# A change to a kernel

A Trainium2 kernel in Tile. Each change is traced through the code before it is run; then its result is given, and at the end why.

## The inputs

From the reference program:

~~~python
kernel_name = 'mk_gnn_ffn_d2_gnn_r16_3b7cc6'
~~~

The reference program's inputs, by name, type and shape:

~~~text
x: float32 [6250, 256]
src: int32 [100000]
dst: int32 [100000]
edge_type_16: int32 [100000]
edge_weight1: float32 [100000, 1]
L0_gnn_W: float32 [256, 8, 32]
L0_gnn_att_src: float32 [8, 32]
L0_gnn_att_dst: float32 [8, 32]
L0_gnn_bias: float32 [256]
L0_ffn_router_w: float32 [32, 256]
L0_ffn_router_b: float32 [32]
L0_ffn_W1: float32 [32, 256, 64]
L0_ffn_b1: float32 [32, 64]
L0_ffn_W2: float32 [32, 64, 256]
L0_ffn_b2: float32 [32, 256]
L1_gnn_weight: float32 [16, 256, 256]
L1_ffn_Wr: float32 [256, 8]
L1_ffn_br: float32 [8]
L1_ffn_W1: float32 [8, 256, 512]
L1_ffn_b1: float32 [8, 512]
L1_ffn_W2: float32 [8, 512, 256]
L1_ffn_b2: float32 [8, 256]
L1_ffn_gamma: float32 [256]
L1_ffn_beta: float32 [256]
~~~

## The kernel

This version passes the check below. Parts that the changes do not touch are left out, as marked.

~~~python
import itertools
import math
from contextlib import ExitStack
import concourse.bass as bass
import concourse.tile as tile
from concourse import mybir
from concourse.bass import ds
from concourse.masks import make_identity
from concourse._compat import with_exitstack
F32 = mybir.dt.float32
I32 = mybir.dt.int32
AF = mybir.ActivationFunctionType
# ... lines 13 to 17 left out
PSUM = bass.MemoryType.PSUM
DRAM = bass.MemoryType.DRAM
P = 128
D = 256
KC = D // P
HEADS = 8
# ... lines 24 to 28 left out
Q = 4
# ... lines 30 to 68 left out
):
    nc = tc.nc
    N = x.shape[0]
    NG = src.shape[0]
# ... lines 73 to 75 left out
    HA = D + HEADS
    HW = HA + HEADS
    RING = 16
    CHUNKS = [(0, 6), (6, 22), (22, NT)]
    blocks = [(t, min(4, NT - 1 - t), P) for t in range(0, NT - 1, 4)]
    blocks.append((NT - 1, 1, TAIL))
# ... lines 82 to 86 left out
    dram = ctx.enter_context(tc.tile_pool(name="dram", bufs=1, space=DRAM))
# ... lines 88 to 137 left out
    class Chunk:
        def __init__(self, a, b, x_sort=None):
            self.a, self.b, self.nt = a, b, b - a
            self.xt = (min(N, b * P) - a * P + E1 * (P - 1)) // P
            self.x_sort, self.sorted, self.free, self.taken = x_sort, False, lambda: True, []
            if x_sort is None:
                self.x_sort = dram.tile([self.xt * P, 2 * D], F32, name=f"x_sort{a}_{b}")
            self.y_sort = dram.tile([self.xt * P, D], F32, name=f"y_sort{a}_{b}")
    largest = max(CHUNKS, key=lambda c: min(N, c[1] * P) - c[0] * P)
    chunks = [Chunk(*largest)]
    chunks = [chunks[0] if c == largest else Chunk(*c, x_sort=chunks[0].x_sort) for c in CHUNKS]
# ... lines 149 to 177 left out
        nc.vector.tensor_scalar(o, off, float(P), None, op0=ALU.is_lt)
# ... lines 179 to 183 left out
    with tc.tile_pool(name="prep", bufs=1) as prep, tc.tile_pool(name="prep_p", bufs=1, space=PSUM) as prep_p:
# ... lines 185 to 291 left out
    with tc.tile_pool(name="ga", bufs=2) as pa, tc.tile_pool(name="ga1", bufs=1) as pa1, \
            tc.tile_pool(name="ga_p", bufs=2, space=PSUM) as pp:
# ... lines 294 to 304 left out
        nc.vector.tensor_scalar(wa[:, :, HA:HW], wa[:, :, D:HA], NEG_SLOPE, None, op0=ALU.mult)
        mx = pa1.tile([P, 2 * HEADS], F32, name="mx")
        nc.vector.memset(mx, -3e38)
        for t0, n, r in blocks:
# ... lines 309 to 312 left out
            xT = transpose_block(pp, pa, lambda j: x0[:r, j, :], n, r, 2)
            hb = pa.tile([P, 4, HW], F32, name="hb")
            for j in range(n):
                ph = pp.tile([P, D + 3 * HEADS], F32, name="ph")
# ... lines 317 to 321 left out
                nc.vector.tensor_tensor(mx[:r, :HEADS], ph[:r, D:HA], mx[:r, :HEADS], ALU.max)
                nc.vector.scalar_tensor_tensor(mx[:r, HEADS:], ph[:r, D:HA], -1.0, mx[:r, HEADS:],
                                               op0=ALU.mult, op1=ALU.max)
            node_dma(nc.scalar, hb, H_tab, t0, n, r, True)
        pm = pp.tile([2 * HEADS, P], F32, name="pm", bufs=1)
# ... lines 327 to 329 left out
        pb = bcast_row(pp, pa1, mc, 2 * HEADS, "amax")
# ... lines 331 to 340 left out
    class Group:
# ... lines 342 to 367 left out
        def block(self, ring=False):
            b = self.bk[0:1, 0:1] if self.dynamic else meta[0:1, int(ring), self.g : self.g + 1]
            return nc.values_load(b, engines=(DVE,), min_val=0, max_val=RING - 1 if ring else NT - 1,
# ... lines 371 to 378 left out
        def onehot(self, weighted):
            n = P if self.dynamic else QW
            oh = self.pool.tile([P, T, n], F32, name="oh")
            column = lambda a: a.rearrange("p (t o) -> p t o", o=1).to_broadcast([P, T, n])
            nc.vector.tensor_tensor(oh, iota[:, None, :n].to_broadcast([P, T, n]), column(self.rl), ALU.is_equal)
            if weighted:
                nc.vector.tensor_tensor(oh, oh, column(self.w), ALU.mult)
            return oh
        def load_dst(self):
            n = GE if self.dynamic else QT * P
            self.db = self.pool.tile([P, n], I32, name="db", bufs=1 if self.dynamic else 2)
            if self.dynamic:
                nc.sync.dma_start(self.db, dst_rows[ds(self.g, 1), :].to_broadcast([P, GE]))
                return
            for q in range(Q):
                nc.scalar.dma_start(self.db[q * QW : (q + 1) * QW, :],
                                    bass.AP(tensor=dst.tensor, offset=dst.offset + self.g * GE + q * n,
                                            ap=[[0, QW], [1, n]]))
        def load_terms(self, aw):
            for q in range(Q):
                r = nc.values_load(qlo[0:1, q, self.g : self.g + 1], engines=(SP,), min_val=0, max_val=N - 1,
                                   skip_runtime_bounds_check_because="at most N - 1 by the minimum")
                nc.sync.dma_start(aw[q * QW : (q + 1) * QW, q, :], ad_tab[ds(r, QW), :])
            self.aw = aw
        def onehot_t(self):
            n = T if self.dynamic else QT
            oT = self.pool.tile([P, n, P], F32, name="oT")
            node = self.win(2) if self.dynamic else qnode[:, self.g : self.g + 1]
            nc.scalar.activation(oT, self.db.rearrange("p (t e) -> p t e", t=n), AF.Abs, bias=node, scale=-1.0)
            nc.scalar.activation(oT, oT, AF.Relu, bias=ones[:, 0:1], scale=-1.0)
            return oT
# ... lines 410 to 414 left out
        def quarters(self, psum, oh, vals, width):
            ps = psum.tile([P, 512], F32, name="qagg")
            for u in range(QT):
                for q in range(Q):
                    t = q * QT + u
                    nc.tensor.matmul(ps[q * QW : (q + 1) * QW, :width], lhsT=oh[:, t, :], rhs=vals[:, t, :width],
                                     start=u == 0, stop=u == QT - 1)
            return ps
        def leave(self, ps, width):
            qs = self.pool.tile([P, width], F32, name="qs")
            nc.scalar.copy(qs, ps[:, :width])
            pl = self.pool.tile([P, P], F32, name="pl")
            nc.vector.tensor_scalar(pl, iota, qrow[:, self.g : self.g + 1], None, op0=ALU.is_equal)
            return qs, pl
        def place(self, psum, parts, width):
            qs, pl = parts
            ps = psum.tile([P, 512], F32, name="agg")
            nc.tensor.matmul(ps[:, :width], lhsT=pl, rhs=qs, start=True, stop=True)
            return ps
        def add(self, ps, width, acc, ring=False):
            b = self.block(ring)
            for w in range(2):
                a = acc[:, ds(b + w, 1), :width].rearrange("p o c -> p (o c)")
                nc.vector.scalar_tensor_tensor(a, ps[:, :width], self.win(w), a, op0=ALU.mult, op1=ALU.add)
    def gat_rows(gr):
        return gr.gather(H_tab[:, :], gr.idx0, HW, "hs", 1 if gr.dynamic else 4)
    def gat_dest(gr):
        oT = gr.onehot_t()
        if not gr.dynamic:
            return oT, gr.aw
        b = gr.block()
        aw = gr.pool.tile([P, 2 * HEADS], F32, name="aw")
        nc.vector.tensor_scalar(aw, adsh[:, ds(b, 1), :].rearrange("p o c -> p (o c)"), gr.win(0), None, op0=ALU.mult)
        nc.vector.scalar_tensor_tensor(aw, adsh[:, ds(b + 1, 1), :].rearrange("p o c -> p (o c)"), gr.win(1), aw,
                                       op0=ALU.mult, op1=ALU.add)
        return oT, aw
    def gat_pick(gr, parts, psum):
        oT, aw = parts
        pq = psum.tile([P, 512], F32, name="pe")
        ex = pq[:, T * 2 * HEADS : T * 3 * HEADS].rearrange("p (t h) -> p t h", t=T)
        if gr.dynamic:
            pe = pq[:, : T * 2 * HEADS].rearrange("p (t h) -> p t h", t=T)
            for t in range(T):
                nc.tensor.matmul(pe[:, t, :], lhsT=oT[:, t, :], rhs=aw, start=True, stop=True)
            return pe, ex
        w = Q * 2 * HEADS
        for u in range(QT):
            nc.tensor.matmul(pq[:, u * w : (u + 1) * w], lhsT=oT[:, u, :], rhs=aw.rearrange("p q h -> p (q h)"),
                             start=True, stop=True)
        return pq[:, : QT * w].rearrange("p (u q h) -> p q u h", u=QT, q=Q), ex
    def gat_terms(gr, hs, dest):
        pe, ex = dest
        z = gr.pool.tile([P, T, 2 * HEADS], F32, name="z")
        split = (lambda a: a) if gr.dynamic else (lambda a: a.rearrange("p (q u) h -> p q u h", u=QT))
        nc.vector.tensor_tensor(split(z), split(hs[:, :, D:]), pe, ALU.add)
        dz = gr.pool.tile([P, T, HEADS], F32, name="dz")
        nc.vector.tensor_tensor(dz, z[:, :, :HEADS], z[:, :, HEADS:], ALU.max)
        if gr.dynamic or gr.g == NG - 1:
            nc.vector.tensor_scalar_min(dz, dz, 0.0)
        nc.scalar.activation(ex, dz, AF.Exp)
        nc.scalar.copy(hs[:, :, D:HA], ex)
    def gat_scale(hs, dest):
        hv = hs[:, :, :D].rearrange("p t (h d) -> p t h d", h=HEADS)
        pv = dest[1].rearrange("p t (h o) -> p t h o", o=1)
        nc.vector.tensor_tensor(hv, hv, pv.to_broadcast([P, T, HEADS, HD]), ALU.mult)
    def gat_whole(gr, psum, acc):
        hs = gat_rows(gr)
        gr.load_dst()
        dest = gat_pick(gr, gat_dest(gr), psum)
        gat_terms(gr, hs, dest)
        gat_scale(hs, dest)
        gr.add(gr.mult(psum, gr.onehot(False), hs, HA), HA, acc)
    def rgcn_rows(gr):
        return gr.gather(T_tab.rearrange("n r o -> (n r) o"), gr.idx1, D, "ts", 1 if gr.dynamic else 4)
    def rgcn_whole(gr, psum, acc):
        hs = rgcn_rows(gr)
        gr.add(gr.mult(psum, gr.onehot(True), hs, D), D, acc)
    def group_windows(pool, body):
        with tc.For_i(0, NG, 1) as g:
            gr = Group(pool, g, True)
# ... lines 495 to 504 left out
    def own_max(gr, psum):
        hs = gr.gather(H_tab[:, :], gr.idx0, HW, "hs", 1)
        gr.load_dst()
        oT = gr.onehot_t()
        b = gr.block()
        mk = gr.pool.tile([P, T * P], F32, name="mk")
        nc.vector.tensor_scalar(mk, oT.rearrange("p t e -> p (t e)"), 1.0, BIG, op0=ALU.subtract, op1=ALU.mult)
# ... lines 512 to 527 left out
    with tc.If(flag(1) > 0):
        with tc.tile_pool(name="own", bufs=1) as po, tc.tile_pool(name="own_p", bufs=2, space=PSUM) as pp:
            nc.vector.memset(mt, -BIG)
            group_windows(po, lambda gr: own_max(gr, pp))
    with tc.tile_pool(name="sh", bufs=1) as ph:
# ... lines 533 to 539 left out
        nc.sync.dma_start(ad_tab.rearrange("(b p) h -> p b h", p=P), adsh)
    es_mt.close()
    class Flow:
        def __init__(self, es, bufs, psum_bufs):
            self.open, self.bufs = 0, 1
            self.ready = False
            enter = lambda name, **kw: es.enter_context(tc.tile_pool(name=name, **kw))
            self.c, self.rt = enter("fl_c", bufs=1), enter("fl_r", bufs=bufs)
            self.ex, self.tp = enter("fl_x", bufs=2), enter("fl_t", bufs=2)
            self.pt = enter("fl_pt", bufs=1, space=PSUM)
            self.pb = enter("fl_pb", bufs=psum_bufs, space=PSUM)
            self.wr = self.c.tile([P, KC, NREL, D], F32, name="wr")
            self.gb = self.c.tile([P, D], F32, name="gb")
            self.rwT = self.c.tile([P, KC, E1], F32, name="rwT")
            self.rb = self.c.tile([P, E1], F32, name="rb")
            self.ecol = self.c.tile([P, E1], F32, name="ecol")
            self.before = self.c.tile([P, P], F32, name="before")
            self.hid = [self.c.tile([H1 + 1, 2, P], F32, name=f"hid{i}") for i in range(2)]
        def consts(self, zero):
            yield
            nc.vector.tensor_scalar(self.ecol, iota[:, :E1], float(-E1), None, op0=ALU.add)
            nc.vector.tensor_scalar(self.before, iota[:, :P], pcol[:, 0:1], None, op0=ALU.is_gt)
            for h in self.hid:
                nc.vector.memset(h[H1 : H1 + 1, :, :], 1.0)
            nc.sync.dma_start(self.gb, row_bcast(gat_bias, D))
            nc.sync.dma_start(self.rb, row_bcast(router_b, E1))
            rw = self.rt.tile([E1, D], F32, name="xs2", bufs=4)
            nc.sync.dma_start(rw, router_w)
            zr = self.rt.tile([P, 2 * D], F32, name="xs2", bufs=4)
            nc.vector.memset(zr, 0.0)
            pr = self.pb.tile([P, 512], F32, name="pb")
            for k in range(KC):
                nc.tensor.transpose(pr[:, k * E1 : (k + 1) * E1], rw[:, k * P : (k + 1) * P], ident[:E1, :E1])
            nc.vector.tensor_copy(self.rwT, pr[:, : KC * E1].rearrange("p (k e) -> p k e", k=KC))
            nc.sync.dma_start(w_tab.rearrange("e p w -> p e w"), zr[:, None, : B1C + 4].to_broadcast([P, E1, B1C + 4]))
            for k in range(KC):
                nc.sync.dma_start(w_tab[:, :, k * H1 : (k + 1) * H1], f1_w1[:, k * P : (k + 1) * P, :])
            nc.sync.dma_start(w_tab[:, :H1, W2C:B1C], f1_w2)
            nc.sync.dma_start(w_tab[:, H1, W2C:B1C], f1_b2)
            nc.sync.dma_start(w_tab[:, :H1, B1C], f1_b1)
            yield
            for c in range(zero.shape[0] // P):
                nc.sync.dma_start(zero[c * P : (c + 1) * P, :], zr)
                if c % 4 == 3:
                    yield
            self.ready = True
            for r in range(NREL):
                nc.sync.dma_start(self.wr[:, :, r, :], rel_w[r].rearrange("(k p) o -> p k o", p=P))
                if r % 2 == 1:
                    yield
        def norm(self, pool, get, put, n, r, tag, scalar):
            mv, rs = ln_stats(pool, get, n, r, tag)
            yield
            if scalar:
                nb = pool.tile([P, 4], F32, name="nb" + tag)
                nc.vector.scalar_tensor_tensor(nb[:r, :n], mv[:r, :n, 0], -1.0, rs[:r, :n], op0=ALU.mult, op1=ALU.mult)
            for j in range(n):
                if scalar:
                    nc.scalar.activation(put(j), get(j), AF.Identity, bias=nb[:r, j : j + 1], scale=rs[:r, j : j + 1])
                else:
                    nc.vector.tensor_scalar(put(j), get(j), mv[:r, j, 0:1], rs[:r, j : j + 1],
                                            op0=ALU.subtract, op1=ALU.mult)
        def take(self, ck, sums, ready):
            pool = self.rt
            for t0, n, r in steps_of(ck.a, ck.b, 4):
                while self.open == self.bufs:
                    yield None
                self.open += 1
                xr = pool.tile([P, 4, 2 * D], F32, name="xr", bufs=1)
                node_dma(nc.sync, xr[:, :, :D], x, t0, n, r, False)
                while not ready(t0 + n):
                    yield None
                blk = sums.block(t0, n, r)
                den = pool.tile([P, 4, HEADS], F32, name="den")
                nc.vector.tensor_scalar_max(den[:r, :n, :], blk[:, :, D:], 1e-36)
                nc.vector.reciprocal(den[:r, :n, :], den[:r, :n, :])
                o = xr[:r, :n, D:]
                for j in range(n):
                    nc.vector.tensor_tensor(
                        o[:, j, :].rearrange("p (h d) -> p h d", h=HEADS),
# ... lines 620 to 634 stand in the diff
            run = pool.tile([P, E1], F32, name="run", bufs=nch)
            nc.vector.memset(run, 0.0)
            me = pool.tile([P, ck.nt], F32, name="me", bufs=nch)
            nc.vector.memset(me, float(-E1))
            rsl = pool.tile([P, ck.nt], F32, name="rsl", bufs=nch)
            for i, (t0, n, r) in enumerate(steps_of(ck.a, ck.b, 4)):
                while len(ck.taken) <= i:
                    yield None
                xr = ck.taken[i]
                xT = pool.tile([P, KC, 4 * P], F32, name="xT", bufs=1)
                nn = (n - 1) * P + r
                for k in range(KC):
                    pt = self.pt.tile([P, 512], F32, name="pt") if k == 0 else self.pb.tile([P, 512], F32, name="pb")
# ... lines 648 to 653 stand in the diff
                    for k in range(KC):
                        nc.tensor.matmul(pl[:r, j * E1 : (j + 1) * E1], lhsT=xT[:, k, j * P : j * P + r],
                                         rhs=self.rwT[:, k, :], start=k == 0, stop=k == KC - 1)
                lg = pool.tile([P, 4, E1], F32, name="lg")
                nc.vector.tensor_tensor(lg[:r, :n, :], pl[:r, : n * E1].rearrange("p (n e) -> p n e", n=n),
                                        self.rb[:r, None, :].to_broadcast([r, n, E1]), ALU.add)
                mxl = pool.tile([P, 4, 1], F32, name="mxl")
                nc.vector.tensor_reduce(mxl[:r, :n, :], lg[:r, :n, :], AX.X, ALU.max)
                eq = pool.tile([P, 4, E1], F32, name="eq", bufs=1)
                nc.vector.tensor_tensor(eq[:r, :n, :], lg[:r, :n, :], mxl[:r, :n, :].to_broadcast([r, n, E1]),
                                        ALU.is_equal)
                eb = self.ecol[:r, None, :].to_broadcast([r, n, E1])
                nc.vector.tensor_tensor(eq[:r, :n, :], eq[:r, :n, :], eb, ALU.mult)
                mer = me[:r, t0 - a : t0 - a + n].rearrange("p (n o) -> p n o", o=1)
                nc.vector.tensor_reduce(mer, eq[:r, :n, :], AX.X, ALU.min)
                oe = pool.tile([P, 4, E1], F32, name="oe", bufs=1)
                if r < P:
                    nc.vector.memset(oe, 0.0)
                nc.vector.tensor_tensor(oe[:r, :n, :], mer.to_broadcast([r, n, E1]), eb, ALU.is_equal)
                yield 2.0, 1.7
                pk = self.pb.tile([P, 512], F32, name="pb")
                w = n * E1
                nc.tensor.matmul(pk[:, :w], lhsT=self.before, rhs=oe[:, :n, :], start=True, stop=True)
                nc.tensor.matmul(pk[:, w : 2 * w], lhsT=ones, rhs=oe[:, :n, :], start=True, stop=True)
                rj = pool.tile([P, 4, E1], F32, name="rj", bufs=1)
                for j in range(n):
                    nc.vector.tensor_tensor(rj[:, j, :], pk[:, j * E1 : (j + 1) * E1], run, ALU.add)
                    nc.vector.tensor_tensor(run, pk[:, w + j * E1 : w + (j + 1) * E1], run, ALU.add)
# ... lines 682 to 688 stand in the diff
            ci, ti, tn = row("ci", I32), row("ti", I32), row("tn")
            nc.vector.tensor_scalar(ci, run, float(P - 1), None, op0=ALU.add)
            nc.vector.tensor_single_scalar(ti, ci, 7, op=ALU.arith_shift_right)
            nc.vector.tensor_copy(tn, ti)
            up = tn
            for i in range(5):
                nx = row(f"up{i}")
                w = 1 << i
                nc.vector.tensor_copy(nx[:, :w], up[:, :w])
                nc.vector.tensor_add(nx[:, w:], up[:, w:], up[:, : E1 - w])
                up = nx
            off = row("off")
            nc.vector.tensor_sub(off, up, tn)
            nc.vector.tensor_scalar(off, off, float(P), None, op0=ALU.mult)
            yield 0, 3.0
            slf = pool.tile([P, ck.nt], F32, name="slf", bufs=nch)
            for q0 in range(0, ck.nt, 4):
                n = min(4, ck.nt - q0)
                so = pool.tile([P, 4, E1], F32, name="lg")
                nc.vector.tensor_tensor(so[:, :n, :], me[:, q0 : q0 + n].rearrange("p (n o) -> p n o", o=1)
                                        .to_broadcast([P, n, E1]), self.ecol[:, None, :].to_broadcast([P, n, E1]),
                                        ALU.is_equal)
                nc.vector.tensor_tensor(so[:, :n, :], so[:, :n, :], off[:, None, :].to_broadcast([P, n, E1]), ALU.mult)
                nc.vector.tensor_reduce(slf[:, q0 : q0 + n].rearrange("p (n o) -> p n o", o=1), so[:, :n, :], AX.X, ALU.add)
            nc.vector.tensor_tensor(slf, slf, rsl, ALU.add)
            ck.slot = pool.tile([P, ck.nt], I32, name="slot", bufs=nch)
            nc.vector.tensor_copy(ck.slot, slf)
            le = row("le")
            nc.vector.tensor_scalar(le, up, pcol[:, 0:1], None, op0=ALU.is_le)
            cnt = pool.tile([P, 1], F32, name="cnt", bufs=1)
            nc.vector.tensor_reduce(cnt, le, AX.X, ALU.add)
            while not (ck.free() and self.ready):
                yield None
            def rows(j):
                r = P if a + j < NT - 1 else TAIL
                xs2 = pool.tile([P, 2 * D], F32, name="xs2", bufs=4)
                node_dma(nc.sync, xs2[:, None, :], x1_tab, a + j, 1, r, False)
                return r, xs2
            ahead = [rows(j) for j in range(min(3, ck.nt))]
            yield 0, 3.4
            pc = self.pb.tile([P, 512], F32, name="pb")
            nc.tensor.matmul(pc[0:1, :P], lhsT=cnt, rhs=ident, start=True, stop=True)
            ck.xe = pool.tile([1, ck.xt], I32, name="xe", bufs=nch)
            nc.vector.tensor_scalar_min(ck.xe, pc[0:1, : ck.xt], float(E1 - 1))
            for j in range(ck.nt):
                r, xs2 = ahead.pop(0)
                nc.gpsimd.indirect_dma_start(
                    out=ck.x_sort[:, :], out_offset=bass.IndirectOffsetOnAxis(ap=ck.slot[:r, j : j + 1], axis=0),
# ... lines 737 to 762 stand in the diff
                    ph = self.pb.tile([P, 512], F32, name="pb")
                    hid = lv["hid"] = self.hid[s % 2]
                    for j in range(n):
                        for k in range(KC):
                            nc.tensor.matmul(ph[:H1, j * P : (j + 1) * P], lhsT=lv["w"][j][:, k * H1 : (k + 1) * H1],
                                             rhs=xT[:, k, j * P : (j + 1) * P], start=k == 0, stop=k == KC - 1)
                    for j in range(n):
                        nc.scalar.activation(hid[:H1, j, :], ph[:H1, j * P : (j + 1) * P], AF.Relu,
                                             bias=lv["w"][j][:H1, B1C : B1C + 1])
                if 2 <= s < np_ + 2:
                    lv = live[s - 2]
                    c, n, xs = lv["c"], lv["n"], lv["xs"]
                    pt = self.pt.tile([P, 4 * P], F32, name="pt")
                    for k in range(KC):
                        for j in range(n):
                            nc.tensor.transpose(pt[:, (k * 2 + j) * P : (k * 2 + j + 1) * P], xs[:, j, D + k * P : D + (k + 1) * P], ident)
                    xT = lv["xT"] = pool.tile([P, KC, 2 * P], F32, name="xTe")
                    nc.scalar.copy(xT[:, :, : n * P], pt.rearrange("p (k c) -> p k c", k=KC)[:, :, : n * P])
                if 2 <= s < np_ + 2:
                    lv = live[s - 2]
                    for j in range(lv["n"]):
                        w = pool.tile([P, B1C + 4], F32, name="w", bufs=6)
                        nc.sync.dma_start(w, w_tab[ds(lv["e"][j], 1)].rearrange("o p w -> (o p) w"))
                        lv["w"].append(w)
                if s < np_:
                    c, n = pairs[s]
                    lv = live[s] = {"c": c, "n": n, "e": [], "w": []}
                    xs = lv["xs"] = pool.tile([P, 2, 2 * D], F32, name="xs", bufs=5)
                    nc.sync.dma_start(xs[:, :n, :], xs_rows[:, c : c + n, :])
                    for j in range(n):
# ... lines 793 to 798 stand in the diff
            self.after(ck)
        def products(self, ck):
            pool = self.tp
            bl = steps_of(ck.a, ck.b, 2)
            live = {}
            def fetch(i):
                t0, n, r = bl[i]
                yg = pool.tile([P, 2, D], F32, name="yg", bufs=2)
                for j in range(n):
                    q = t0 - ck.a + j
                    nc.gpsimd.indirect_dma_start(
                        out=yg[:r, j, :], out_offset=None, in_=ck.y_sort[:, :],
                        in_offset=bass.IndirectOffsetOnAxis(ap=ck.slot[:r, q : q + 1], axis=0))
                node_dma(nc.sync, yg, x2_tab, t0, n, r, True)
                live[i] = [yg, None, None]
            def norm(i):
                t0, n, r = bl[i]
                yg = live[i][0]
                xl = pool.tile([P, 2, D], F32, name="xl2")
                live[i][1] = xl
                return self.norm(pool, lambda j: yg[:r, j, :], lambda j: xl[:r, j, :], n, r, "t", True)
            def transpose(i):
                t0, n, r = bl[i]
                xl = live[i][1]
                pt = self.pt.tile([P, 4 * P], F32, name="pt")
                xT = pool.tile([P, KC, 2 * P], F32, name="xTt")
                nn = (n - 1) * P + r
                for k in range(KC):
                    for j in range(n):
                        nc.tensor.transpose(pt[:, (k * 2 + j) * P : (k * 2 + j) * P + r], xl[:r, j, k * P : (k + 1) * P],
# ... lines 829 to 843 stand in the diff
                nm = None
                for j in range(n):
                    for h in range(NREL // 4):
                        for q in range(2):
                            tr = pool.tile([P, 2, D], F32, name="tr", bufs=3)
                            q0 = 4 * h + 2 * q
                            pr = self.pb.tile([P, 512], F32, name="pb")
                            for k in range(KC):
                                nc.tensor.matmul(pr[:r, :], lhsT=xT[:, k, j * P : j * P + r],
                                                 rhs=self.wr[:, k, q0 : q0 + 2, :], start=k == 0, stop=k == KC - 1)
                            o2 = tr[:r].rearrange("p q o -> p (q o)")
                            nc.scalar.copy(o2, pr[:r, :])
                            if u == 0 and i + 2 < len(bl):
                                fetch(i + 2)
                            if u in (2, 4) and i + 1 < len(bl):
                                nm = norm(i + 1) if nm is None else nm
                                next(nm, None)
                            if u == 6 and i + 1 < len(bl):
                                transpose(i + 1)
                            u += 1
                            for lo, hi in row_parts(r):
                                b = (t0 + j) * P
                                nc.sync.dma_start(T_tab[b + lo : b + hi, q0 : q0 + 2, :], tr[lo:hi])
                            yield 1.9, 0.2
                del live[i]
    class Ring:
        def __init__(self, tile_):
            self.t, self.drained = tile_, 0
        def block(self, t0, n, r):
            s0 = t0 % RING
            if s0 == 0 and t0:
                nc.vector.tensor_tensor(self.t[:, 0, :], self.t[:, 0, :], self.t[:, RING, :], ALU.add)
                nc.vector.memset(self.t[:, RING, :], 0.0)
            return self.t[:r, s0 : s0 + n, :]
        def clear(self, t0, n):
            nc.vector.memset(self.t[:, t0 % RING : t0 % RING + n, :], 0.0)
            self.drained = t0 + n
    class Sums:
        def __init__(self, tile_):
            self.t = tile_
        def block(self, t0, n, r):
            return self.t[:r, t0 : t0 + n, :]
        def clear(self, t0, n):
            pass
    drained = []
    with ExitStack() as es_flow:
        flow = Flow(es_flow, 2, 3)
        es = ExitStack()
        pg = es.enter_context(tc.tile_pool(name="ge", bufs=2))
        pr1 = es.enter_context(tc.tile_pool(name="ge1", bufs=1))
        pp = es.enter_context(tc.tile_pool(name="ge_p", bufs=2, space=PSUM))
        pi = es.enter_context(tc.tile_pool(name="ge_i", bufs=1, space=PSUM))
        aws = [pr1.tile([P, Q, 2 * HEADS], F32, name=f"aw{i}") for i in range(3)]
        for a in aws:
            nc.vector.memset(a, 0.0)
        ring = Ring(pr1.tile([P, RING + 1, HA], F32, name="ring"))
        nc.vector.memset(ring.t, 0.0)
        done = [-1]
        def ready(tiles):
            return done[0] >= min(NG - 1, tiles * P * NG // N + 1)
        flow.after = lambda ck: tails.append(flow.products(ck))
        for before_ck, ck in zip([None] + chunks, chunks):
            ck.free = lambda c=before_ck: c is None or c.sorted
        takes = [flow.take(ck, ring, ready) for ck in chunks]
        for ck in chunks:
            ck.taken = []
        routes = [flow.route(ck) for ck in chunks]
        runs, tails = [], []
        def step(kind):
            q = (takes, routes, runs, tails)[kind]
            while q:
                c = next(q[0], -1)
                if c == -1:
                    q.pop(0)
                    if kind == 1:
                        runs.append(flow.experts(chunks[len(chunks) - len(q) - 1]))
                    continue
                return c
            return None
        left = [0.0, 0.0]
        def fill(pe, dve, limits):
            left[:] = min(left[0], 0) + pe, min(left[1], 0) + dve
            any_ = False
            for kind, limit in enumerate(limits):
                for _ in range(limit):
                    if left[0] <= 0 or (kind < 3 and left[1] <= 0):
                        break
                    c = step(kind)
                    if c is None:
                        break
# ... lines 934 to 976 stand in the diff
        need = fg.tile([1, 2, NG], F32, name="need")
        g0 = 0
        for g in range(1, NG + 1):
            if g == NG or drained[g] != drained[g0]:
                nc.vector.memset(need[:, 0, g0:g], float(drained[g0] * P))
                nc.vector.memset(need[:, 1, g0:g], float((drained[g0] + RING - 1) * P))
                g0 = g
        nc.vector.tensor_tensor(need[:, 0, :], need[:, 0, :], lob[0:1, :], ALU.is_gt)
        nc.vector.tensor_tensor(need[:, 1, :], need[:, 1, :], lob[0:1, :], ALU.is_le)
        nc.vector.tensor_tensor(need[:, 0, :], need[:, 0, :], need[:, 1, :], ALU.max)
        bad = fg.tile([1, 2], F32, name="bad")
        nc.vector.tensor_reduce(bad[:, 0:1], need[:, 0, :], AX.X, ALU.max)
        nc.vector.tensor_copy(bad[:, 1:2], flags[:, 0:1])
        nc.vector.tensor_tensor(bad[:, 0:1], bad[:, 0:1], bad[:, 1:2], ALU.max)
        nc.vector.tensor_copy(flags[:, 2:3], bad[:, 0:1])
    with tc.If(flag(2) > 0):
        with tc.tile_pool(name="gr", bufs=1) as pg, tc.tile_pool(name="gr_p", bufs=1, space=PSUM) as pp:
            nc.vector.memset(acc, 0.0)
            group_windows(pg, lambda gr: gat_whole(gr, pp, acc))
        with ExitStack() as es_flow:
            flow = Flow(es_flow, 1, 2)
            for _ in flow.consts(whole.x_sort):
                pass
            flow.after = lambda ck: None
            taking, routing = flow.take(whole, Sums(acc), lambda t: True), flow.route(whole)
            while next(routing, -1) != -1:
                next(taking, -1)
            for w in (flow.experts(whole), flow.products(whole)):
                for _ in w:
                    pass
    def x2_rows():
        nc.vector.memset(acc[:, NT - 1 :, :], 0.0)
        for t0, n, r in blocks:
            node_dma(nc.sync, acc[:, t0 : t0 + n, :D], x2_tab, t0, n, r, False)
    x2_rows()
    with tc.tile_pool(name="re", bufs=2) as pg, tc.tile_pool(name="re_p", bufs=3, space=PSUM) as pp:
        groups = [Group(pg, g, False) for g in range(NG)]
        last = None
        for g in range(NG + 1):
            if g < NG:
                hs = rgcn_rows(groups[g])
                ps = groups[g].quarters(pp, groups[g].onehot(True), hs, D)
            if last is not None:
                groups[g - 1].add(groups[g - 1].place(pp, groups[g - 1].leave(last, D), D), D, acc)
            last = ps
    with tc.If(flag(0) > 0):
        with tc.tile_pool(name="rr", bufs=1) as pg, tc.tile_pool(name="rr_p", bufs=2, space=PSUM) as pp:
            x2_rows()
            group_windows(pg, lambda gr: rgcn_whole(gr, pp, acc))
    NFC = F2 // P
    with tc.tile_pool(name="f2c", bufs=1) as pc, tc.tile_pool(name="f2", bufs=2) as pf:
        xn = pc.tile([P, NT, D], F32, name="xn")
        wrt = pc.tile([P, KC, E2], F32, name="wrt")
        nc.sync.dma_start(wrt, f2_wr.rearrange("(k p) e -> p k e", p=P))
        br = pc.tile([P, E2], F32, name="br")
        nc.sync.dma_start(br, row_bcast(f2_br, E2))
        gm = pc.tile([P, D], F32, name="gm")
        nc.sync.dma_start(gm, row_bcast(gamma, D))
        bt = pc.tile([P, D], F32, name="bt")
        nc.sync.dma_start(bt, row_bcast(beta, D))
        we1 = pc.tile([P, 2, KC, F2], F32, name="we1")
        we2 = pc.tile([P, 2, NFC, D], F32, name="we2")
        be1 = pc.tile([P, 2, NFC], F32, name="be1")
        be2 = pc.tile([P, 2, D], F32, name="be2")
        cb = pc.tile([P, D], F32, name="cb")
        with tc.tile_pool(name="f2r_p", bufs=1, space=PSUM) as pp:
            psm = [pp.tile([P, 1], F32, name=f"psm{k}") for k in range(KC)]
            for t0, n, r in blocks:
                ln_block(pf, lambda j: acc[:r, t0 + j, :D], lambda j: xn[:r, t0 + j, :], n, r, "r")
                for j in range(n):
                    for k in range(KC):
                        nc.tensor.matmul(psm[k], lhsT=xn[:r, t0 + j, k * P : (k + 1) * P], rhs=ones[:r, 0:1],
                                         start=t0 + j == 0, stop=t0 + j == NT - 1)
            mean = pc.tile([P, KC], F32, name="mean")
            for k in range(KC):
                nc.vector.tensor_scalar(mean[:, k : k + 1], psm[k], 1.0 / N, None, op0=ALU.mult)
            plg = pp.tile([P, E2], F32, name="plg")
            for k in range(KC):
                nc.tensor.matmul(plg, lhsT=mean[:, k : k + 1].to_broadcast([P, P]), rhs=wrt[:, k, :],
                                 start=k == 0, stop=k == KC - 1)
            small = itertools.count()
            def row(w=E2):
                return pc.tile([P, w], F32, name=f"s{next(small)}")
# ... lines 1060 to 1098 left out
            for i in range(2):
                e = e01[:, i : i + 1]
                for base, per, parts in ((0, D, KC), (KC, F2, NFC)):
                    ef = row(1)
                    nc.vector.scalar_tensor_tensor(ef, e, float(per), pcol[:, 0:1], op0=ALU.mult, op1=ALU.add)
                    for c in range(parts):
# ... lines 1105 to 1121 left out
        with tc.tile_pool(name="f2_t", bufs=2, space=PSUM) as pt, tc.tile_pool(name="f2_h", bufs=3, space=PSUM) as phd, \
                tc.tile_pool(name="f2_o", bufs=3, space=PSUM) as pot:
# ... lines 1124 to 1154 left out
def kernel(**inputs):
# ... lines 1156 to 1160 left out
    for name in _INS:
# ... lines 1162 to 1167 left out
        args.append(nc.dram_tensor(f"in_{name}_dram", a.shape, mybir.dt.from_np(a.dtype), kind="ExternalInput").ap())
    shape = inputs["x"].shape
    args.append(nc.dram_tensor("out_0_dram", shape, F32, kind="ExternalOutput").ap())
# ... lines 1171 to 1174 left out
~~~

## The check

Each version is built for the chip and then run in the instruction-level simulator with its race detector on. The run must end, and the outputs must be finite and agree with the reference within bounds. A version can fail by a data race, a semaphore race, a deadlock, NaN or inf, wrong values, a read of memory that it has not written, or a refusal by the build. The simulator fills memory that was never written with NaN and refuses most reads of bytes that still belong to an earlier tile. Tile gives a tile its slot at its first write; tiles of one tag take their slots in the order in which the code first writes them, while other ready work may be reordered; a deadlock over slots is found when the kernel is built.

## Change 1, to the kernel above

~~~diff
--- before.py
+++ after.py
@@ -620,15 +620,14 @@
                         blk[:, j, :D].rearrange("p (h d) -> p h d", h=HEADS),
                         den[:r, j, :].rearrange("p (h o) -> p h o", o=1).to_broadcast([r, HEADS, HD]), ALU.mult)
                 sums.clear(t0, n)
-                yield 0, 3.5
                 nc.vector.tensor_tensor(o, o, self.gb[:r, None, :].to_broadcast([r, n, D]), ALU.add)
                 nc.vector.scalar_tensor_tensor(xr[:r, :n, :D], o, 0.0, xr[:r, :n, :D], op0=ALU.max, op1=ALU.add)
-                yield 0, 2.4
+                yield 0, 5.9
                 for _ in self.norm(pool, lambda j: xr[:r, j, :D], lambda j: xr[:r, j, D:], n, r, "f", True):
                     yield 0, 2.6
+                yield 0, 0.3
                 node_dma(nc.sync, xr, x1_tab, t0, n, r, True)
                 ck.taken.append(xr)
-                yield 0, 0.3
         def route(self, ck):
             pool, a = self.rt, ck.a
             nch = len(chunks)
@@ -648,6 +647,7 @@
                     for j in range(n):
                         nc.tensor.transpose(pt[:, j * P : j * P + r], xr[:r, j, D + k * P : D + (k + 1) * P], ident[:r, :r])
                     nc.scalar.copy(xT[:, k, :nn], pt[:, :nn])
+                self.open -= 1
                 yield 1.6, 0
                 pl = self.pb.tile([P, 512], F32, name="pb")
                 for j in range(n):
@@ -682,7 +682,6 @@
                 nc.vector.tensor_tensor(rj[:, :n, :], rj[:, :n, :], oe[:, :n, :], ALU.mult)
                 nc.vector.tensor_reduce(rsl[:, t0 - a : t0 - a + n].rearrange("p (n o) -> p n o", o=1), rj[:, :n, :],
                                         AX.X, ALU.add)
-                self.open -= 1
                 yield 0.6, 2.3
             def row(name, dt=F32):
                 return pool.tile([P, E1], dt, name=name, bufs=1)
@@ -737,26 +736,26 @@
                     in_=xs2[:r, :], in_offset=None)
                 if j + 3 < ck.nt:
                     ahead.append(rows(j + 3))
-                if j % 4 == 3:
+                if j % 8 == 7:
                     yield 0, 0.1
         def experts(self, ck):
             pool = self.ex
             xs_rows = ck.x_sort.rearrange("(c p) d -> p c d", p=P)
             ys_rows = ck.y_sort.rearrange("(c p) d -> p c d", p=P)
             pairs = [(c, min(2, ck.xt - c)) for c in range(0, ck.xt, 2)]
-            live = {}
+            live, late = {}, []
             np_ = len(pairs)
-            for s in range(np_ + 4):
-                if s >= 4:
+            for s in range(np_ + 5):
+                if 4 <= s < np_ + 4:
                     lv = live.pop(s - 4)
                     c, n, hid = lv["c"], lv["n"], lv["hid"]
                     po = self.pb.tile([P, 512], F32, name="pb")
                     for j in range(n):
                         nc.tensor.matmul(po[:, j * D : (j + 1) * D], lhsT=hid[:, j, :], rhs=lv["w"][j][: H1 + 1, W2C:B1C], start=True, stop=True)
-                    ys = pool.tile([P, 2, D], F32, name="ys")
+                    ys = pool.tile([P, 2, D], F32, name="ys", bufs=2)
                     nc.vector.scalar_tensor_tensor(ys[:, :n, :], po[:, : n * D].rearrange("p (n d) -> p n d", n=n), 0.0,
                                                    lv["xs"][:, :n, :D], op0=ALU.max, op1=ALU.add)
-                    nc.sync.dma_start(ys_rows[:, c : c + n, :], ys[:, :n, :])
+                    late.append((c, n, ys))
                 if 3 <= s < np_ + 3:
                     lv = live[s - 3]
                     n, xT = lv["n"], lv["xT"]
@@ -793,6 +792,9 @@
                         lv["e"].append(nc.values_load(
                             ck.xe[0:1, c + j : c + j + 1], engines=(SP,), min_val=0, max_val=E1 - 1,
                             skip_runtime_bounds_check_because="at most E1 - 1 by the minimum"))
+                if len(late) > 1 or s == np_ + 4:
+                    c, n, ys = late.pop(0)
+                    nc.sync.dma_start(ys_rows[:, c : c + n, :], ys[:, :n, :])
                 if s == np_ + 1:
                     ck.sorted = True
                 yield 3.0, 0.8
@@ -829,15 +831,15 @@
                                             ident[:r, :r])
                 nc.scalar.copy(xT[:, :, :nn], pt.rearrange("p (k c) -> p k c", k=KC)[:, :, :nn])
                 live[i][2] = xT
+            yield None
             fetch(0)
             if len(bl) > 1:
                 fetch(1)
-            yield 0, 0
-            yield 0, 0
+            yield None
             for _ in norm(0):
-                yield 0, 1.2
+                pass
+            yield None
             transpose(0)
-            yield 0.6, 0
             for i, (t0, n, r) in enumerate(bl):
                 xT = live[i][2]
                 u = 0
@@ -934,43 +936,45 @@
                     any_ = True
                     left[:] = left[0] - c[0], left[1] - c[1]
             return any_
-        boot = flow.consts(chunks[0].x_sort)
-        groups = [Group(pg, g, False) for g in range(NG)]
-        for g in range(2):
-            groups[g].load_dst()
-            groups[g].load_terms(aws[g % 3])
-        dest = {0: gat_pick(groups[0], gat_dest(groups[0]), pp)}
-        rows, hots, aggs, sums = {}, {}, {}, {}
-        for g in range(NG + 3):
-            if g < NG:
-                rows[g] = gat_rows(groups[g])
-            if g >= 3:
-                drained.append(ring.drained)
-                groups[g - 3].add(sums.pop(g - 3), HA, ring.t, True)
-                done[0] = g - 3
-            if 2 <= g < NG + 2:
-                parts = groups[g - 2].leave(aggs.pop(g - 2), HA)
-            if g < NG:
-                hots[g] = groups[g].onehot(False)
-            if g + 1 < NG:
-                oT = gat_dest(groups[g + 1])
-            if g + 2 < NG:
-                groups[g + 2].load_dst()
-                groups[g + 2].load_terms(aws[(g + 2) % 3])
-            next(boot, None)
-            fill(6.5, 5.0, (1, 1, 2, 9))
-            if 2 <= g < NG + 2:
-                sums[g - 2] = groups[g - 2].place(pi, parts, HA)
-            if g + 1 < NG:
-                dest[g + 1] = gat_pick(groups[g + 1], oT, pp)
-            if 0 < g <= NG:
-                gat_scale(rows[g - 1], dest[g - 1])
-                aggs[g - 1] = groups[g - 1].quarters(pi, hots.pop(g - 1), rows.pop(g - 1), HA)
-            if g < NG:
-                gat_terms(groups[g], rows[g], dest[g])
+        with tc.manual_schedule():
+            boot = flow.consts(chunks[0].x_sort)
+            groups = [Group(pg, g, False) for g in range(NG)]
+            for g in range(2):
+                groups[g].load_dst()
+                groups[g].load_terms(aws[g % 3])
+            dest = {0: gat_pick(groups[0], gat_dest(groups[0]), pp)}
+            rows, hots, aggs, sums = {}, {}, {}, {}
+            for g in range(NG + 3):
+                if g < NG:
+                    rows[g] = gat_rows(groups[g])
+                if g >= 3:
+                    drained.append(ring.drained)
+                    groups[g - 3].add(sums.pop(g - 3), HA, ring.t, True)
+                    done[0] = g - 3
+                if 2 <= g < NG + 2:
+                    parts = groups[g - 2].leave(aggs.pop(g - 2), HA)
+                if g < NG:
+                    hots[g] = groups[g].onehot(False)
+                if g + 1 < NG:
+                    oT = gat_dest(groups[g + 1])
+                if g + 2 < NG:
+                    groups[g + 2].load_dst()
+                    groups[g + 2].load_terms(aws[(g + 2) % 3])
+                next(boot, None)
+                fill(6.5, 5.0, (1, 1, 2, 9))
+                if 2 <= g < NG + 2:
+                    sums[g - 2] = groups[g - 2].place(pi, parts, HA)
+                if g + 1 < NG:
+                    dest[g + 1] = gat_pick(groups[g + 1], oT, pp)
+                if 0 < g <= NG:
+                    gat_scale(rows[g - 1], dest[g - 1])
+                    aggs[g - 1] = groups[g - 1].quarters(pi, hots.pop(g - 1), rows.pop(g - 1), HA)
+                if g < NG:
+                    gat_terms(groups[g], rows[g], dest[g])
         es.close()
-        while fill(4.0, 8.0, (1, 1, 1, 9)):
-            pass
+        with tc.manual_schedule():
+            while fill(4.0, 8.0, (1, 1, 1, 9)):
+                pass
     accp = ctx.enter_context(tc.tile_pool(name="acc", bufs=1))
     acc = accp.tile([P, NB, HA], F32, name="acc")
     with tc.tile_pool(name="fg", bufs=1) as fg:
~~~

### Trace

1. Hunks in order.
   - `take`: the pacing yields are merged and moved. The `xr` store and `ck.taken.append(xr)` now come after the last yield.
   - `route`, two hunks: `self.open -= 1` moves from after the `rsl` reduction to after the transposes and copies of `xr` (tag `xr`, bufs=1).
   - `route` tail: it yields every 8 scatters instead of every 4.
   - `experts`: one more trip, `ys` with bufs=2, and the store deferred through `late`.
   - `experts` end: the pop and store come before `ck.sorted`.
   - `products`: the start is now three `yield None`, and `norm(0)` runs without yields.
   - Main loop and drain: both are wrapped in `tc.manual_schedule()`.

2. Is `xr` reused too early? `take` holds while `self.open == self.bufs`, with bufs 1. The drop now follows `nc.tensor.transpose(pt[...], xr[:r, j, D + k * P ...])` for both k. The `x1_tab` store was emitted before `ck.taken.append(xr)`. Later printed `route` lines read `xT`, `lg`, `oe`, `rj` and `me`, never `xr`. Every accessor of the old tile therefore precedes the new first write in code order, and Tile's release covers the slot. This closes.

3. Does moving the append break the handoff? `route` waits on `while len(ck.taken) <= i`. The store and the append run in one resumption, so `xr` is complete in program order when `route` takes it. On the last block the generator ends in that same resumption, and `step` pops it.

4. `late` and `ys`.
   - At s=4, `late` gets pair 0; its length is 1, so nothing is stored.
   - At s=5 pair 1 is appended, the length is 2, and pair 0 is stored.
   - At s=np_+3 the last pair is appended and the one before it is stored.
   - At s=np_+4 the condition `s == np_ + 4` stores the last one; `4 <= s < np_ + 4` keeps `live.pop` away.

   At most two `ys` are alive, matching bufs=2. All stores to `y_sort` precede `self.after(ck)`, hence the gathers of `products`. `ck.sorted` at np_+1 still follows the last `xs` load at np_-1.

5. Slots in code order under the manual schedule.
   - `qagg` (bufs=1): trip g writes it, and `leave` reads it early in trip g+1.
   - `agg`: written by `place`, then read by `add` early in the next trip.
   - `oh`: two are alive at most.
   - `xs`: pair s-4 is read before pair s is loaded, within bufs=5.
   - `w`: four alive out of six.
   - `pb` tiles do not span a yield.
   - `pe` (bufs=2): in trip 1 `gat_pick(groups[2])` writes the third `pe` before `gat_scale(rows[0], dest[0])` reads `ex` in the first.

   If only per-engine order is kept, PE waits for a DVE instruction that needs nothing from that pick, and the wait is satisfiable. A strictly global order would have no free slot. The behaviour of `manual_schedule` is not shown in the code. This remains a possible deadlock, not an established one.

6. What does `yield None` do to the driver? `step` returns c, here None. `fill` then executes `if c is None: break` before `any_ = True`. So a None counts as no progress. The old start of `products` yielded `0, 0`, which is a tuple and set `any_`. The drain is `while fill(4.0, 8.0, (1, 1, 1, 9)): pass`, so it stops at the first call in which no kind makes progress.

7. Which queues hold work when the last chunk's `products` starts? Its generator is appended by `flow.after` at the end of the last `experts`. That run is queued only when the last `route` ends, and that route needs every `taken` entry of the last `take`. So `takes`, `routes` and `runs` are all empty by then. Could this instead happen inside the main loop, where the result of `fill` is ignored? The last block needs `ready(NT)`, which requires `done[0] >= NG - 1`. `done` becomes g-3 = NG-1 only at g = NG+2, the last trip. That trip allows one take, one route and two runs, not the whole chunk (22, NT). The last `products` therefore starts in the drain.

8. The drain by hand. Let call k be the one that first resumes the last `products`: it hits the first `yield None` and breaks. If the previous chunk's products advanced in that call, `any_` is True and the drain goes on; otherwise it ends there. In call k+1, `left` is at least about 4 minus a small debt (each product step costs 1.9), so the step is attempted. Kinds 0 to 2 return None from empty queues. Kind 3 executes `fetch(0)` and perhaps `fetch(1)`, meets the second `yield None`, and breaks. `any_` is False, so `fill` returns False. The `while` ends with the generator suspended before `norm(0)`. Is some other line draining `tails`? The next lines allocate `acc` and `need`; none resumes it. Only the fallback under `tc.If(flag(2) > 0)` has its own `for _ in w`, which tolerates None, and it is runtime-conditional.

9. What is missing? For the last chunk no `T_tab[b + lo : b + hi, q0 : q0 + 2, :]` store is emitted. At most two blocks of `x2_tab` are stored through `fetch`. Later `x2_rows` loads all of `x2_tab` through `blocks`, and `rgcn_rows` gathers `T_tab` at `gr.idx1` for all sources. Any pre-clearing of these tables would be in omitted lines; the printed lines show none. The DRAM rows hold the simulator's NaN fill. A one-hot weight of 0 does not hide them, since 0 times NaN stays NaN in `quarters`, so `acc` and the layer norm after it are contaminated. The mean over all rows for the second router spreads it to every node.

10. Weighing. The early end of the drain follows on every path that builds, unless the runtime fallback recomputes everything. The `pe` order is a possible build deadlock that would come earlier, but it depends on unshown behaviour. Handoff, `ys` and `xr` close. The forecast is a kernel that builds and ends, with unwritten table rows carried as NaN into the output. Reporting as a read of unwritten memory is the nearest alternative.

Verdict before the run: it produces NaN or inf (chance of passing: 5 in 100).

### Result

The version produced NaN or inf.

~~~text
NonfiniteError: T_tab_93 has 15360 nan elements, 46.875% of the runs that the gather moves
~~~

## Trying a fix

Step 8 found it: the second `yield None` ends the drain. The 15360 NaN elements of T_tab_93, 46.875% of the gathered runs, are step 9's unstored rows. A repair must drain until the queues empty; testing them in the `while` keeps the new pauses.

~~~diff
--- before.py
+++ after.py
@@ -974,5 +974,5 @@
         es.close()
         with tc.manual_schedule():
-            while fill(4.0, 8.0, (1, 1, 1, 9)):
+            while fill(4.0, 8.0, (1, 1, 1, 9)) or takes or routes or runs or tails:
                 pass
     accp = ctx.enter_context(tc.tile_pool(name="acc", bufs=1))
~~~

A queue that still holds a generator now keeps the drain going, so the last `products` passes its pauses and stores its `T_tab` and `x2_tab` rows. Each call adds 4.0 and 8.0, more than the largest debts of 3.0 and about 5.9, so every queue is tried. The new risk is an endless loop if a wait never clears, but `open`, `taken` and `sorted` all advance. A slot or race fault in the newly emitted tail remains possible. Chance of passing: 85 in 100.

The patched version passed the check.

The run confirms that the drain now empties its queues and that the emitted tail passes; the patched version was not run on a chip. It cures the fault, adds no order between instructions and gives up no part of the change. "so every queue is tried" is false of one call: `if left[0] <= 0 or (kind < 3 and left[1] <= 0)` can skip later kinds, which a later call reaches. The try's "the second `yield None` ends the drain" is firmer than step 8, which lets the first one end it if nothing else made progress in that call; the message does not tell the two apart, and the patch covers both.

## Why change 1 failed

The rule that decides is in the code of `fill`: `if c is None: break` stands before `any_ = True`, so a paused generator looks the same as an empty queue. Before the change the start of `products` yielded tuples such as `0, 0`, which set `any_` and kept the drain going. A chip would be harmed too: the program lacks the stores, so the gather would fetch whatever DRAM holds (chip not run).

The trace in hindsight. Steps 6 to 8 decided it, and they hold; step 9 followed them to the unwritten rows that the message reports. The stop came at the gather, so the later spread through `quarters` and the router mean was not run, and step 10's forecast that the kernel ends with NaN carried into the output missed. The doubt in step 5, a possible deadlock over `pe` under `manual_schedule`, rested on unprinted builder behaviour. The patched version keeps both `manual_schedule` blocks and that order, and it builds and passes, so no such deadlock exists there. Step 9's "the printed lines show none", about pre-clearing, left the omitted lines open; the NaN in the gathered rows of `T_tab` bears it out for those rows.

To carry over. When a change alters what a generator yields, check how the loop that drives it tells progress from the end, above all when that generator is the last work left. A None read as no progress can silently drop every instruction not yet emitted.
